# A change to a kernel

A Trainium2 kernel in Tile. Each change is traced through the code before it is run; then its result is given, and at the end why.

## The reference

~~~python
import numpy as np
import jax
import jax.numpy as jnp
def _softmax(x, axis=-1):
    return jax.nn.softmax(x, axis=axis)
def _gelu(x):
    return jax.nn.gelu(x, approximate=True)
def _silu(x):
    return jax.nn.silu(x)
def _sigmoid(x):
    return jax.nn.sigmoid(x)
def _layernorm(x, axis=-1, eps=1e-05):
    m = jnp.mean(x, axis=axis, keepdims=True)
    v = jnp.var(x, axis=axis, keepdims=True)
    return (x - m) / jnp.sqrt(v + eps)
def _scatter_add(tgt, idx, src, axis=0):
    return tgt.at[idx].add(src)
def _segment_sum(src, seg, n):
    return jax.ops.segment_sum(src, seg, n)
kernel_name = 'mk_gnn_preln_d1_gnn_r16_5f8bbf'
def setup_inputs(seed: int=0):
    np.random.seed(seed)
    _w = jnp.asarray
    def _rec_inputs():
        import jax
        import jax.numpy as jnp
        _gk = jax.random.key(seed)
        x = -0.0006008 + 1.001 * jax.random.normal(jax.random.fold_in(_gk, 1), (6250, 256), jnp.float32)
        src = jax.random.randint(jax.random.fold_in(_gk, 2), (100000,), 0, 6250, jnp.int32)
        dst = jnp.minimum((6250 * jax.random.uniform(jax.random.fold_in(_gk, 3), (100000,)) ** 2.0).astype(jnp.int32), 99999)
        _o = jnp.argsort(dst, stable=True)
        src = src[_o]
        dst = dst[_o]
        return (x, src, dst)
    x, src, dst = _rec_inputs()
    def _L0_gnn_setup():
        import jax, jax.numpy as jnp
        import numpy as np
        N_NODES = 625
        N_EDGES = 20000
        IN_F, HID_F, OUT_F = (256, 512, 256)
        def _glorot(key, shape):
            lim = np.sqrt(6.0 / (shape[0] + shape[1]))
            return jax.random.uniform(key, shape, jnp.float32, -lim, lim)
        def _sage_mean(h, src, dst, n, deg, W_self, W_neigh, b):
            msum = jax.ops.segment_sum(h[src], dst, num_segments=n)
            h_neigh = msum / jnp.clip(deg, 1.0)[:, None]
            return h @ W_self + h_neigh @ W_neigh + b
        def _sage_pool(h, src, dst, n, deg, W_pool, b_pool, W_self, W_neigh, b):
            hp = jax.nn.relu(h @ W_pool + b_pool)
            hmax = jax.ops.segment_max(hp[src], dst, num_segments=n)
            hmax = jnp.where(deg[:, None] > 0, hmax, 0.0)
            return h @ W_self + hmax @ W_neigh + b
        def _sage_gcn(h, src, dst, n, deg, W_neigh, b):
            msum = jax.ops.segment_sum(h[src], dst, num_segments=n)
            h_neigh = (msum + h) / (deg + 1.0)[:, None]
            return h_neigh @ W_neigh + b
        key = jax.random.key(seed)
        ks = jax.random.split(key, 16)
        inp = {'features': jax.random.normal(ks[0], (N_NODES, IN_F), jnp.float32), 'edge_src': jax.random.randint(ks[1], (N_EDGES,), 0, N_NODES, jnp.int32), 'edge_dst': jax.random.randint(ks[2], (N_EDGES,), 0, N_NODES, jnp.int32), 'W1_self': _glorot(ks[3], (IN_F, HID_F)), 'W1_neigh': _glorot(ks[4], (IN_F, HID_F)), 'b1': jnp.zeros((HID_F,), jnp.float32), 'W2_pool': _glorot(ks[5], (HID_F, HID_F)), 'b2_pool': jnp.zeros((HID_F,), jnp.float32), 'W2_self': _glorot(ks[6], (HID_F, HID_F)), 'W2_neigh': _glorot(ks[7], (HID_F, HID_F)), 'b2': jnp.zeros((HID_F,), jnp.float32), 'W3_neigh': _glorot(ks[8], (HID_F, HID_F)), 'b3': jnp.zeros((HID_F,), jnp.float32), 'W4_self': _glorot(ks[9], (HID_F, HID_F)), 'W4_neigh': _glorot(ks[10], (HID_F, HID_F)), 'b4': jnp.zeros((HID_F,), jnp.float32), 'W_fc': _glorot(ks[11], (HID_F, OUT_F)), 'b_fc': jnp.zeros((OUT_F,), jnp.float32)}
        return inp
    _L0_gnn_all = _L0_gnn_setup()
    _L0_gnn_in = {k: v for k, v in _L0_gnn_all.items() if k in ('W1_self', 'W1_neigh', 'b1', 'W2_pool', 'b2_pool', 'W2_self', 'W2_neigh', 'b2', 'W3_neigh', 'b3', 'W4_self', 'W4_neigh', 'b4', 'W_fc', 'b_fc')}
    del _L0_gnn_all
    return {'x': x, 'src': src, 'dst': dst, 'L0_gnn_W1_self': _L0_gnn_in['W1_self'], 'L0_gnn_W1_neigh': _L0_gnn_in['W1_neigh'], 'L0_gnn_b1': _L0_gnn_in['b1'], 'L0_gnn_W2_pool': _L0_gnn_in['W2_pool'], 'L0_gnn_b2_pool': _L0_gnn_in['b2_pool'], 'L0_gnn_W2_self': _L0_gnn_in['W2_self'], 'L0_gnn_W2_neigh': _L0_gnn_in['W2_neigh'], 'L0_gnn_b2': _L0_gnn_in['b2'], 'L0_gnn_W3_neigh': _L0_gnn_in['W3_neigh'], 'L0_gnn_b3': _L0_gnn_in['b3'], 'L0_gnn_W4_self': _L0_gnn_in['W4_self'], 'L0_gnn_W4_neigh': _L0_gnn_in['W4_neigh'], 'L0_gnn_b4': _L0_gnn_in['b4'], 'L0_gnn_W_fc': _L0_gnn_in['W_fc'], 'L0_gnn_b_fc': _L0_gnn_in['b_fc']}
def reference(x, src, dst, L0_gnn_W1_self, L0_gnn_W1_neigh, L0_gnn_b1, L0_gnn_W2_pool, L0_gnn_b2_pool, L0_gnn_W2_self, L0_gnn_W2_neigh, L0_gnn_b2, L0_gnn_W3_neigh, L0_gnn_b3, L0_gnn_W4_self, L0_gnn_W4_neigh, L0_gnn_b4, L0_gnn_W_fc, L0_gnn_b_fc):
    import jax
    import jax.numpy as jnp
    def _L0_gnn_ref(features, edge_src, edge_dst, W1_self, W1_neigh, b1, W2_pool, b2_pool, W2_self, W2_neigh, b2, W3_neigh, b3, W4_self, W4_neigh, b4, W_fc, b_fc):
        import jax, jax.numpy as jnp
        import numpy as np
        N_NODES = 625
        N_EDGES = 20000
        IN_F, HID_F, OUT_F = (256, 512, 256)
        def _glorot(key, shape):
            lim = np.sqrt(6.0 / (shape[0] + shape[1]))
            return jax.random.uniform(key, shape, jnp.float32, -lim, lim)
        def _sage_mean(h, src, dst, n, deg, W_self, W_neigh, b):
            msum = jax.ops.segment_sum(h[src], dst, num_segments=n)
            h_neigh = msum / jnp.clip(deg, 1.0)[:, None]
            return h @ W_self + h_neigh @ W_neigh + b
        def _sage_pool(h, src, dst, n, deg, W_pool, b_pool, W_self, W_neigh, b):
            hp = jax.nn.relu(h @ W_pool + b_pool)
            hmax = jax.ops.segment_max(hp[src], dst, num_segments=n)
            hmax = jnp.where(deg[:, None] > 0, hmax, 0.0)
            return h @ W_self + hmax @ W_neigh + b
        def _sage_gcn(h, src, dst, n, deg, W_neigh, b):
            msum = jax.ops.segment_sum(h[src], dst, num_segments=n)
            h_neigh = (msum + h) / (deg + 1.0)[:, None]
            return h_neigh @ W_neigh + b
        n = features.shape[0]
        deg = jax.ops.segment_sum(jnp.ones(edge_dst.shape[0], features.dtype), edge_dst, num_segments=n)
        h = _sage_mean(features, edge_src, edge_dst, n, deg, W1_self, W1_neigh, b1)
        h = _sage_pool(h, edge_src, edge_dst, n, deg, W2_pool, b2_pool, W2_self, W2_neigh, b2)
        h = _sage_gcn(h, edge_src, edge_dst, n, deg, W3_neigh, b3)
        h = _sage_mean(h, edge_src, edge_dst, n, deg, W4_self, W4_neigh, b4)
        return h @ W_fc + b_fc
    h = jnp.maximum(_layernorm(x, axis=-1), 0.0)
    x = x + _L0_gnn_ref(h, src, dst, L0_gnn_W1_self, L0_gnn_W1_neigh, L0_gnn_b1, L0_gnn_W2_pool, L0_gnn_b2_pool, L0_gnn_W2_self, L0_gnn_W2_neigh, L0_gnn_b2, L0_gnn_W3_neigh, L0_gnn_b3, L0_gnn_W4_self, L0_gnn_W4_neigh, L0_gnn_b4, L0_gnn_W_fc, L0_gnn_b_fc)
    return x
_drawn_inputs = setup_inputs
def setup_inputs(seed=0):
    import zlib
    import numpy as np
    out = dict(_drawn_inputs(seed))
    spreads = {'L0_gnn_b1': (0.0, 0.1),
     'L0_gnn_b2_pool': (0.0, 0.1),
     'L0_gnn_b2': (0.0, 0.1),
     'L0_gnn_b3': (0.0, 0.1),
     'L0_gnn_b4': (0.0, 0.1),
     'L0_gnn_b_fc': (0.0, 0.1)}
    factors = {}
    for name, (base, spread) in spreads.items():
        noise = np.random.default_rng([zlib.crc32(name.encode()), seed]).standard_normal(out[name].shape)
        drawn = base * np.exp(spread * noise) if base else spread * noise
        out[name] = jnp.asarray(drawn.astype(out[name].dtype))
    for name, factor in factors.items():
        out[name] = (out[name] * factor).astype(out[name].dtype)
    return out
~~~

## The kernel

This version passes the check below. Parts that the changes do not touch are left out, as marked.

~~~python
import math
from contextlib import ExitStack, nullcontext
import concourse.bass as bass
import concourse.tile as tile
from concourse import mybir
from concourse.masks import make_identity
from concourse._compat import with_exitstack
F32 = mybir.dt.float32
BF16 = mybir.dt.bfloat16
F16 = mybir.dt.float16
F8 = mybir.dt.float8e4
I32 = mybir.dt.int32
AF = mybir.ActivationFunctionType
ALU = mybir.AluOpType
AX = mybir.AxisListType
PSUM = bass.MemoryType.PSUM
DRAM = bass.MemoryType.DRAM
P = 128
EPS = 1e-5
PAD = 8191
G = 4
# ... lines 22 to 28 stand in the diff
EARLY_AT = 250
def _edges_below(n, E, N):
    f = math.sqrt(min(n, N) / N)
    return E * f, Z_SIGMA * math.sqrt(E * f * (1.0 - f))
def _edges_between(lo, hi, E, N):
    p = math.sqrt(min(hi, N) / N) - math.sqrt(lo / N)
    return E * p + Z_SIGMA * math.sqrt(E * p * (1.0 - p))
@with_exitstack
def kernel_body(ctx, tc, *aps):
    nc = tc.nc
    keep = ctx.enter_context(tc.tile_pool(name="keep", bufs=1))
    bad = keep.tile([P, 8], F32, name="bad")
    nc.vector.memset(bad, 0.0)
    flag = []
    def settle(fp, pp):
        worst = fp.tile([P, 1], F32, name="worst")
        nc.vector.tensor_reduce(worst, bad, AX.X, ALU.max)
        ones = fp.tile([P, P], F32, name="ones_f")
        nc.vector.memset(ones, 1.0)
        pw = pp.tile([P, 1], F32, name="pw_f")
        nc.tensor.matmul(pw, ones, worst, start=True, stop=True)
        odd = fp.tile([P, 1], F32, name="odd")
        nc.vector.tensor_scalar(odd, pw, 1.0, None, op0=ALU.min)
        oddI = fp.tile([P, 1], I32, name="oddI")
        nc.vector.tensor_copy(oddI, odd)
        flag.append(nc.values_load(oddI[:1, :1], min_val=0, max_val=1))
    fast_path(tc, bad, settle, *aps)
    general = flag[0]
    with tc.If(general > 0):
        general_path(tc, *aps)
@with_exitstack
def fast_path(
    ctx, tc, bad, settle, x, src, dst,
    W1_self, W1_neigh, b1, W2_pool, b2_pool, W2_self, W2_neigh, b2,
    W3_neigh, b3, W4_self, W4_neigh, b4, W_fc, b_fc, out,
):
    nc = tc.nc
    N, FI = x.shape
    E = src.shape[0]
    FH = W1_self.shape[1]
    FO = W_fc.shape[1]
    NT = (N + P - 1) // P
    NFULL = N // P
    NREM = N - NFULL * P
    NP = NT * P
    T = (E + P - 1) // P
    EP = T * P
    KI = FI // P
    KH = FH // P
    LG = 7
    assert NT % LG == 0 and FO == FI and 2 * FO == FH and E % 16 == 0 and sum(BLOCKS) == T
    JR = (T + P - 1) // P
    EX = JR * P * P
    NG = (T + G - 1) // G
    g_of = []
    for d in range(NT):
        m, s = _edges_below(d * P, E, N)
        m1, s1 = _edges_below((d + 1) * P, E, N)
        g0 = int(max(0.0, m - s) // (G * P)) if d else 0
        g1 = NG - 1 if d == NT - 1 else min(NG - 1, int((m1 + s1) // (G * P)))
        g_of.append((g0, g1))
    JC = g_of[HUB[0]][0] * G // P
    offs = [0]
    for tb in BLOCKS:
        offs.append(offs[-1] + tb * P)
    NB = len(BLOCKS)
    b_of = []
    for d in range(NT):
        m, s = _edges_below(d * P, E, N)
        m1, s1 = _edges_below((d + 1) * P, E, N)
        lo, hi = max(0.0, m - s) if d else 0.0, m1 + s1
        bl = [b for b in range(NB) if offs[b + 1] > lo and (offs[b] < hi or b == 0)]
        if d == NT - 1 and NB - 1 not in bl:
            bl.append(NB - 1)
        b_of.append((bl[0], bl[-1]))
    H1, H3, H4 = HUB
    WT, WT2 = P // WIN, P // WIN2
    NW1 = WT * H1
    NW = NW1 + WT2 * (H4 - H1)
    NC = 4
    assert H1 <= H3 <= H4 and NW1 == P and NW + 1 <= NC * P
    first_of = [w * WIN if w < NW1 else H1 * P + (w - NW1) * WIN2 for w in range(NW + 1)]
    k_of = [math.ceil(_edges_between(lo, hi, E, N) / P) for lo, hi in zip(first_of, first_of[1:])]
    assert all(p >= q for p, q in zip(k_of[:NW1], k_of[1:NW1])) and set(k_of[NW1:]) == {1}
# ... lines 113 to 123 left out
    assert EX >= E + k_of[0] * P + P
# ... lines 125 to 132 left out
    assert all(tb % 2 == 0 for tb in BLOCKS)
# ... lines 134 to 143 left out
    with tc.tile_pool(name="pads", bufs=1) as pp:
        npad = EX - E
        assert npad % 32 == 0
# ... lines 147 to 181 left out
    LOOKS = ((0, 13), (13, 25), (25, 37), (37, NT))
# ... lines 183 to 189 left out
    at = 0
    for g0, g1 in g_of:
        m_at.append(at)
        at += g1 - g0 + 1
# ... lines 194 to 200 left out
    def bank(pool, tag, name, shape=None, bufs=None):
        t = pool.tile([P, FH], F32, tag=one_tag.get(id(pool), tag), name=name, **({"bufs": bufs} if bufs else {}))
        if shape is None:
            return t
        n = math.prod(shape)
# ... lines 206 to 296 left out
    def build_narrow(d, keys, pool, psb, copies):
# ... lines 298 to 300 left out
        for v in range(WT2):
# ... lines 302 to 315 left out
            def run(v=v):
# ... lines 317 to 323 left out
                nc.tensor.matmul(pb[:, i * NT : (i + 1) * NT, :].rearrange("p s c -> p (s c)"),
                                 held["hs", v // 4][:, v % 4, :], held.pop(("hm", v)),
# ... lines 326 to 333 left out
                def look(n):
                    s0, s1 = LOOKS[n]
                    at = NW1 + len(LOOKS) * (d - H1) + n
                    many = pool.tile([P, 13, P], BF16, name="many", bufs=1)
                    nc.scalar.activation(many[:, : s1 - s0, :], A[:, s0:s1, :], AF.Relu,
                                         bias=less, accum_out=most[:, at : at + 1])
                if i == 1:
                    for f in copies[:2]:
                        f()
                    del copies[:2]
                    copies.insert(0, copy)
                    if v == WT2 - 1:
                        copies.extend(lambda n=n: look(n) for n in range(len(LOOKS)))
# ... lines 347 to 349 left out
    class Hub:
        def __init__(self, work=(), look=LOOK):
            self.look = look
            self.work, self.hot_at = [], []
            self.done = 0
            self.hot = 0
            self.passed = 0
            self.add(work)
        def add(self, work):
            for w in work:
                if isinstance(w, tuple) and w[0]:
                    self.hot_at.append(len(self.work))
                elif not isinstance(w, tuple):
                    w = (None, w)
                self.work.append(w)
        def left(self):
            return len(self.work) - self.done
        def rest(self):
            at = set(self.hot_at[: self.hot])
            return [(None if i in at else w[0], w[1])
                    for i, w in enumerate(self.work) if i >= self.done]
        def advance(self, to):
            while self.done < min(to, len(self.work)):
                if self.work[self.done][0]:
                    self.passed += 1
                while self.hot < min(self.passed + self.look, len(self.hot_at)):
                    self.work[self.hot_at[self.hot]][0]()
                    self.hot += 1
                self.work[self.done][1]()
                self.done += 1
# ... lines 380 to 382 left out
    def sums(pool, psg, table, F, srcT, keyT, jb, h, done, deep, hub, wait=0, counts=0, todo=None, rest=0,
# ... lines 384 to 390 left out
        before = hub.done
# ... lines 392 to 403 left out
        for g in range(g_of[h][0], NG):
            pg = bank(psg, "pg", "pg", (2 * F if wide else F + counts,))
            n = min(G, T - g * G)
            for k in range(n):
# ... lines 408 to 425 left out
                at = j - j0 + 1
                if at > wait:
                    hub.advance(before + math.ceil((len(hub.work) - before) * (at - wait)
                                                   / (T - j0 - wait - rest)))
                while len(pair) < 2 and todo:
                    pair.append([todo.pop(0), 0])
                for i, t in enumerate(list(pair)):
# ... lines 433 to 435 left out
                    if next(t[0], None) is None:
                        pair.remove(t)
                if aside and next(aside[0], None) is None:
                    aside.pop(0)
            for d in range(h, NT):
# ... lines 441 to 451 left out
                if g == g1:
                    todo.append(done(d, acc.pop(d)))
        while aside:
            for _ in aside.pop(0):
# ... lines 456 to 552 left out
    made = Hub(build(0, As[0], (sk1, mk1, 0), bpool, psb1, part0))
    with ExitStack() as pro:
# ... lines 555 to 601 left out
        def inverse(g):
            mv, sd = norms.pop(g)
# ... lines 604 to 606 left out
        def scaled(g):
            i0, LG = groups[g]
            xt = xts[g]
            mv, rs = norms.pop(g)
# ... lines 611 to 733 left out
        def window_turn(b):
            got = wrows.pop(b)
# ... lines 736 to 742 left out
        def window_put(b):
            mk, pt = mk1 if b < RB1 // P else mkR, turned.pop(b)
# ... lines 745 to 772 left out
        def flip_put(i):
            r, put, c0, n = parts_e[i]
            nc.vector.tensor_copy(
                put[:, c0 * P : (c0 + n) * P],
                flipped.pop(i)[:, :n, :].rearrange("p a b -> p (a b)"),
# ... lines 778 to 856 left out
        def rows_of_dst(g):
# ... lines 858 to 878 left out
            elif g == 5:
                begins_put(0, W1, pas.pop(0))
# ... lines 881 to 885 left out
            if g == 8:
                begins_put(W1, RB, pas.pop(1))
# ... lines 888 to 903 left out
            if g >= 13:
                made.advance(made.done + 2)
        with tc.manual_schedule(engines={mybir.EngineType.DVE}):
# ... lines 907 to 917 left out
            for g in range(len(groups)):
# ... lines 919 to 929 left out
                if g >= 3:
                    next(steps, None)
# ... lines 932 to 936 left out
    with ExitStack() as on:
# ... lines 938 to 941 left out
        wk = on.enter_context(tc.tile_pool(name="fl1", bufs=2))
# ... lines 943 to 946 left out
        def own_ahead():
            for d in range(AHEAD, NT):
                pt = bank(pst, "pt", "pt_o", (2 * KI, P))
                for k in range(KI):
                    for part in range(3):
                        c = part * FI + k * P
                        nc.tensor.matmul(pt[:, k, :], Z1[:, d, c : c + P], ident_b,
                                         start=(part == 0), stop=(part == 2))
                t = wk.tile([P, KI, P], F32, name="tho", bufs=1)
                nc.scalar.copy(t, pt[:, :KI, :])
                nc.sync.dma_start(tab_t[d][:, : KI * P].rearrange("p (k n) -> p k n", n=P), t)
                yield 1
                yield 1
                ph = bank(psm, "pm", "pm_o")
                for k in range(KI):
                    nc.tensor.matmul(ph, t[:, k, :], Wa[:, k, :], start=(k == 0),
                                     stop=(k == KI - 1))
                    yield 1
                own1[d] = wk.tile([P, FH], F32, name=f"own{d}", bufs=1)
                nc.vector.tensor_add(own1[d], ph, crow)
                yield 1
                yield 1
        def done1(d, acc):
            r = rmean[:, d : d + 1]
            nc.vector.tensor_copy(deg[:, d : d + 1], acc[:, FI : FI + 1])
            nc.vector.tensor_scalar_max(r, acc[:, FI : FI + 1], 1.0)
            nc.vector.reciprocal(r, r)
            o = only[:, d : d + 1]
            nc.vector.tensor_scalar(o, acc[:, FI + 1 : FI + 2], float(P), None, op0=ALU.mult)
            nc.vector.tensor_add(o, o, acc[:, FI + 2 : FI + 3])
            m1 = wk.tile([P, FI], F32, name="m1")
            nc.scalar.activation(m1, acc[:, :FI], AF.Copy, scale=r)
            yield 1
            yield 1
            yield 1
            pt = bank(pst, "pt", "pt_m", (2 * KI, P))
            h0 = KI if d >= AHEAD else 0
            if not h0:
                for k in range(KI):
                    for part in range(3):
                        c = part * FI + k * P
                        nc.tensor.matmul(pt[:, k, :], Z1[:, d, c : c + P], ident_b,
                                         start=(part == 0), stop=(part == 2))
            for k in range(KI):
                nc.tensor.transpose(pt[:, KI + k, :], m1[:, k * P : (k + 1) * P], ident)
            th = wk.tile([P, 2 * KI, P], F32, name="th")
            nc.scalar.copy(th[:, h0:, :], pt[:, h0:, :])
            nc.sync.dma_start(tab_t[d][:, h0 * P :].rearrange("p (k n) -> p k n", n=P),
                              th[:, h0:, :])
            yield 1
            yield 1
            yield 1
            yield 1
            ph = bank(psm, "pm", "pm_hp")
            if not h0:
                for k in range(KI):
                    nc.tensor.matmul(ph, th[:, k, :], Wa[:, k, :], start=(k == 0), stop=False)
            yield 1
            while d >= NT - 3 and not ended:
                yield 1
            with behind(ended):
                for k in range(KI):
                    nc.tensor.matmul(ph, th[:, KI + k, :], Wb[:, k, :], start=bool(h0 and k == 0),
                                     stop=(k == KI - 1))
            hp = wk.tile([P, FH], F32, name="hpf")
            nc.vector.tensor_add(hp, ph, own1[d] if h0 else crow)
            nc.scalar.activation(hp, hp, AF.Relu)
            nc.sync.dma_start(tab_p[d * P : (d + 1) * P, :], hp)
        todo = []
        As.append(wk.tile([P, NT, P], F8, name="A1", bufs=1))
        builds = [None] + [build(d, As[d % 2], (sk1, mk1, 0), bpool, psb1) for d in range(1, H1)]
        denses = [dense(range(NT), lambda s, A=As[d % 2]: A[:, s, :], h0_row, FI, psd,
                        lambda acc, d=d: todo.append(done1(d, acc)), extra=3)
                  for d in range(H1)]
        work = []
        for d in range(H1):
            work += merged(denses[d], builds[d + 1]) if d + 1 < H1 else denses[d]
        hub = Hub(made.rest() + work)
        sums(wk, psg, tab_h, FI, srcT, keyT, JC * P, H1, done1, 14, hub, counts=3, todo=todo, rest=24,
             aside=[own_ahead(), tail_checks(wk), segments()])
# ... lines 1027 to 1033 stand in the diff
        nc.vector.tensor_sub(exc, inc, deg)
        diff = t(P)
        nc.gpsimd.iota(diff, pattern=[[1, P]], base=0, channel_multiplier=-1,
                       allow_small_or_imprecise_dtypes=True)
        nc.vector.tensor_scalar(diff, diff, 0.0, None, op0=ALU.is_gt)
        ones = t(P)
        nc.vector.memset(ones, 1.0)
        ps = bank(psm, "pm", "ps_n", (NT,))
        nc.tensor.matmul(ps, ones, exc, start=True, stop=False)
        nc.tensor.matmul(ps, diff, deg, start=False, stop=True)
        nc.vector.tensor_copy(beg, ps)
        nc.vector.tensor_add(end, beg, deg)
        d1, has = t(), t()
        nc.vector.tensor_scalar(d1, deg, 1.0, None, op0=ALU.add)
        nc.vector.reciprocal(rgcn, d1)
        nc.vector.tensor_scalar(has, deg, 0.0, None, op0=ALU.is_gt)
        yield
        q, ok, pF, t_, off, lone = t(), t(), t(), t(), t(), t()
        nc.vector.tensor_scalar(lone, deg, 1.0, None, op0=ALU.is_equal)
        pI = t(NT, I32)
        for b, tb in reversed(list(enumerate(BLOCKS))):
            z = float(run_at[b] + kept[b] * P)
            nc.vector.tensor_scalar(q, end, float(offs[b + 1]), -1.0 - offs[b], op0=ALU.min,
                                    op1=ALU.add)
            nc.vector.scalar_tensor_tensor(ok, q, 0.0, has, op0=ALU.is_ge, op1=ALU.mult)
            nc.vector.scalar_tensor_tensor(ok, beg, float(offs[b + 1]), ok, op0=ALU.is_lt,
                                           op1=ALU.mult)
            nc.vector.tensor_mul(q, q, ok)
            yield
            nc.vector.tensor_scalar(pI, q, 1.0 / tb, None, op0=ALU.mult)
            nc.vector.tensor_copy(pF, pI)
            nc.vector.scalar_tensor_tensor(t_, pF, -float(tb), q, op0=ALU.mult, op1=ALU.add)
            nc.vector.tensor_scalar(off, t_, 0.0, None, op0=ALU.is_lt)
            nc.vector.tensor_sub(pF, pF, off)
            nc.vector.scalar_tensor_tensor(t_, off, float(tb), t_, op0=ALU.mult, op1=ALU.add)
            yield
            nc.vector.tensor_scalar(off, t_, float(tb), None, op0=ALU.is_ge)
            nc.vector.tensor_add(pF, pF, off)
            nc.vector.scalar_tensor_tensor(t_, off, -float(tb), t_, op0=ALU.mult, op1=ALU.add)
            yield
            kept_row(b, t_, pI, off)
            nc.vector.scalar_tensor_tensor(t_, t_, float(P), pF, op0=ALU.mult, op1=ALU.add)
            yield
            nc.vector.scalar_tensor_tensor(off, pF, float(tb), beg, op0=ALU.mult,
                                           op1=ALU.subtract)
            nc.vector.tensor_scalar(off, off, -float(offs[b]), None, op0=ALU.is_ge)
            if b:
                nc.vector.tensor_scalar(pF, pF, float(kept[b] * P + 1), None, op0=ALU.add)
                nc.vector.tensor_sub(pF, pF, t_)
                nc.vector.tensor_mul(pF, pF, off)
                nc.vector.tensor_add(t_, t_, pF)
            else:
                nc.vector.tensor_mul(off, off, ok)
                nc.vector.tensor_scalar(pF, pF, 1.0, None, op0=ALU.add)
                nc.vector.tensor_mul(pF, pF, off)
                nc.vector.tensor_scalar(pF, pF, -1.0, None, op0=ALU.add)
                for d in last_tiles:
                    lanes = bank(psm, "pm", "lanes", (P,))
                    nc.tensor.transpose(lanes, pF[:, d : d + 1].to_broadcast([P, P]), ident)
                    yield
                    takes[d] = pool.tile([P, P], F32, name=f"takes{d}", bufs=1)
                    nc.vector.tensor_scalar(takes[d], lanes, pidx, None, op0=ALU.is_equal)
            yield
            nc.vector.tensor_scalar(t_, t_, float(run_at[b]), None, op0=ALU.add)
            nc.vector.tensor_sub(off, only, t_)
            nc.vector.tensor_mul(off, off, lone)
            nc.vector.tensor_add(t_, t_, off)
            nc.vector.tensor_scalar(t_, t_, -z, None, op0=ALU.add)
            nc.vector.tensor_mul(t_, t_, ok)
            nc.vector.tensor_scalar(rows_of[b], t_, z, None, op0=ALU.add)
            yield
        for k in range(4):
            over = t()[:1, :]
            nc.vector.memset(over, 0.0)
            if k % 2:
                nc.vector.tensor_tensor(over[:, H1 : NT - 1], lim[:, k, H1 : NT - 1],
                                        beg[:1, H1 + 1 :], op=ALU.is_lt)
            else:
                nc.vector.tensor_tensor(over[:, H1:], lim[:, k, H1:], beg[:1, H1:], op=ALU.is_gt)
            nc.vector.tensor_reduce(bad[:1, 4 + k : 5 + k], over, AX.X, ALU.max)
# ... lines 1114 to 1133 left out
    with tc.tile_pool(name="fl2c", bufs=1) as ck, ExitStack() as late:
# ... lines 1135 to 1190 left out
        wk = late.enter_context(tc.tile_pool(name="fl2", bufs=2))
# ... lines 1192 to 1258 left out
        def last_done2(d):
# ... lines 1260 to 1286 left out
            first = total(d, 0)
# ... lines 1288 to 1297 left out
            nc.vector.tensor_tensor(hT, hT, turned(first, "pt_last"), op=ALU.max)
# ... lines 1299 to 1327 left out
            for t in tots[1:]:
                nc.vector.tensor_tensor(hm, hm, t, op=ALU.max)
            yield
            pt = bank(pst, "pt", "pt_hTf", (KH, P))
            for j in range(KH):
                nc.tensor.transpose(pt[:, j, :], hm[:, j * P : (j + 1) * P], ident)
            yield
            hT = wk.tile([P, KH, P], F32, name="hTf")
            nc.scalar.copy(hT, pt)
            yield
            pm = bank(psm, "pm", "pm_prf")
            for k in range(KI):
                nc.tensor.matmul(pm, th[:, k, :], usA[:, k, :], start=(k == 0), stop=False)
            yield
            for k in range(KI):
                nc.tensor.matmul(pm, th[:, KI + k, :], usB[:, k, :], start=False, stop=False)
            yield
            for c in range(KH):
                nc.tensor.matmul(pm, hT[:, c, :], un[:, c, :], start=False, stop=(c == KH - 1))
                if c == 1:
                    yield
            yield
            yield
            yield
            r3 = row_parts(d)
            hi, mid, lo = (r3[:, i * FH : (i + 1) * FH] for i in range(3))
            nc.scalar.copy(hi, pm)
            yield
            while d == last_begun and not last_turn:
                yield
            with behind(last_turn):
                nc.tensor.matmul(pm, minus_b, hi, start=False, stop=True, skip_group_check=True)
            yield
            nc.scalar.copy(mid, pm)
            yield
            with behind(last_turn):
                nc.tensor.matmul(pm, minus_b, mid, start=False, stop=True, skip_group_check=True)
            yield
            nc.scalar.copy(lo, pm)
            nc.scalar.dma_start(tab_r[d * P : (d + 1) * P, :], r3)
            if EARLY[0] <= d < EARLY[1]:
                ready.append((d, r3))
                if len(ready) == BATCH or d == EARLY[0]:
                    early_products()
            yield
        BATCH = 4
        ready = []
        early = Hub()
        early_pool = []
        summed = []
        def take_sums():
            while summed:
                add3(*summed.pop(0))
        def early_products():
            batch = dict(ready)
            ss = sorted(batch)
            ready.clear()
            for d in range(H3):
                got = {}
                def load(d=d, got=got):
                    got[0] = early_pool[0].tile([P, BATCH, P], F8, name="ae", bufs=16)
                    nc.sync.dma_start(got[0][:, : len(ss), :].bitcast(BF16),
                                      tab_a[d, :, ss[0] : ss[-1] + 1, :])
                work = dense(ss, lambda s, got=got: got[0][:, s - ss[0], :],
                             lambda s: batch[s], FH, psd, lambda v, d=d: summed.append((d, v)),
                             own=d)
                def then(w):
                    take_sums()
                    w()
                early.add([(load, work[0])] + [lambda w=w, i=i: then(w) if i == len(work) - 2 else w()
                                               for i, w in enumerate(work[1:])])
        todo = []
        for _ in chains():
            pass
        finding = node_rows(wk, psm)
        for _ in range(7):
            next(finding)
        steps = products2(wpool)
        copies = []
        first, rest = (
# ... lines 1408 to 1414 stand in the diff
            n = rows.shape[1]
            nc.sync.dma_start(
                runs[b][r0 * P : (r0 + n) * P, :].rearrange("(g p) f -> p g f", p=P), rows)
        tiles, begun2, begun_at = [], 0, 0
        ends = []
        now = []
        at = 0
        for b in reversed(range(NB)):
            tb = BLOCKS[b]
            t0 = offs[b] // P
            run = psr.tile([P, FH], F32, name="run")
            for s0 in range(0, tb, G2):
                X = (xmore if at // G2 % 2 else xpool).tile([P, G2, FH], F32, name="X2")
                for k in range(G2):
                    t = t0 + s0 + k
                    nc.gpsimd.indirect_dma_start(
                        out=X[:, k, :], out_offset=None, in_=tab_p,
                        in_offset=bass.IndirectOffsetOnAxis(ap=srcI[:, t : t + 1], axis=0),
                    )
                    row, st = X[:, k, :], same[:, t : t + 1]
                    if s0 + G2 >= tb:
                        step(row, X[:, 0, :] if k else run, st, row)
                        if k:
                            stored(b, s0 // 2, X)
                    elif k == 0 and s0:
                        step(run, run, st, row)
                    elif k:
                        held = run if s0 else X[:, 0, :]
                        if s0 == 0:
                            step(run, held, st, row)
                        step(X[:, 0, :], row, st, held)
                        if s0:
                            step(run, run, st, row)
                        stored(b, s0 // 2, X[:, :1, :])
                    at += 1
                    if at > 8:
                        next(steps, None)
                        if todo and next(todo[0], 0) == 0:
                            todo.pop(0)
                    if at >= 130 and at % 12 == 0:
                        next(finding, None)
                    if at == MADE_AT:
                        for _ in steps:
                            pass
                        top.close()
                        early_pool.append(
# ... lines 1461 to 1469 stand in the diff
                        for _ in finding:
                            pass
                    if b == 0 and not tiles and not ends and last_tiles and at >= T - 14:
                        now += [last_done2(d) for d in last_tiles]
                        last_tiles.clear()
                    if s0 + k > 2 and ends and next(ends[0], 0) == 0:
                        ends.pop(0)
                        tiles += [d for d in reversed(range(NT)) if b_of[d][0] == last_b]
                    if (tiles and not (b and ends) and at >= begun_at + (11 if b else 7)
                            and begun2 < NT * (at - FIRST_AT) / (T - 36 - FIRST_AT)):
                        begun_at = at
                        now.append(done2(tiles.pop(0)))
                        begun2 += 1
                    for g in list(now):
                        if next(g, 0) == 0:
                            now.remove(g)
            end = carry(b, X[:, 1, :])
            next(end)
            ends.append(end)
            last_b = b
        for _ in end:
            pass
        now += [last_done2(d) for d in last_tiles]
        now += [done2(d) for d in tiles]
        while now:
            for g in list(now):
                if next(g, 0) == 0:
                    now.remove(g)
        for f in copies:
            f()
        early.advance(len(early.work))
        take_sums()
        nc.vector.tensor_scalar(most[:, :NW1], most[:, :NW1], less, None, op0=ALU.add)
        nc.vector.tensor_reduce(bad[:, 3:4], most, AX.X, ALU.max)
        nc.vector.tensor_scalar(bad[:, 3:4], bad[:, 3:4], 0.0, None, op0=ALU.is_gt)
    upto2.close()
    def stream(pool, chunks):
        got = {}
        where = {(d, s): i for i, (d, s0, s1) in enumerate(chunks) for s in range(s0, s1)}
        def load(i):
            if i >= len(chunks):
                return
            d, s0, s1 = chunks[i]
            got[i] = pool.tile([P, 7, P], F8, name="ac", bufs=5)
            t = got[i][:, : s1 - s0, :]
            nc.scalar.dma_start(t.bitcast(BF16), tab_a[d, :, s0:s1, :])
        for i in range(4):
            load(i)
        def block(d, s):
            i = where[d, s]
            if s == chunks[i][1]:
                load(i + 4)
            return got[i][:, s - chunks[i][1], :]
        return block
    def resident(pool, table, F, s0, s1):
        zt = pool.tile([P, s1 - s0, 3 * F], BF16, name=f"zt{s0}", bufs=1)
        nc.sync.dma_start(zt, table[s0 * P : s1 * P, :].rearrange("(c p) f -> p c f", p=P))
        return {s: zt[:, s - s0, :] for s in range(s0, s1)}
    with ExitStack() as on:
        psd = on.enter_context(tc.tile_pool(name="psd3", bufs=2, space=PSUM))
        psg = on.enter_context(tc.tile_pool(name="psg3", bufs=3, space=PSUM))
# ... lines 1531 to 1538 stand in the diff
        with tc.tile_pool(name="fl3", bufs=2) as wk:
            def done3(d, acc):
                q = wk.tile([P, FH], F32, name="q", bufs=2)
                if d < H3:
                    nc.vector.tensor_add(q, acc, acc3[d])
                    nc.vector.scalar_tensor_tensor(q, q, rgcn[:, d : d + 1], qrow,
                                                   op0=ALU.mult, op1=ALU.add)
                else:
# ... lines 1547 to 1553 stand in the diff
                        yield 1
                        yield 1
                    own = bank(psm, "pm", "pm_own")
                    for part in range(3):
                        nc.tensor.matmul(own, ident_b, z[:, part * FH : (part + 1) * FH],
                                         start=(part == 0), stop=(part == 2))
                    yield 1
                    nc.vector.tensor_add(acc, acc, own)
                    nc.vector.scalar_tensor_tensor(q, acc, rgcn[:, d : d + 1], qrow,
                                                   op0=ALU.mult, op1=ALU.add)
                q3 = Z4[d] if d in Z4 else wk.tile([P, 3 * FO], BF16, name="q3")
                parts(q[:, FO:], FO, q3)
                nc.sync.dma_start(tab_s[d * P : (d + 1) * P, :], q3)
                nc.sync.dma_start(xq[d * P : (d + 1) * P, :], q[:, :FO])
                yield 1
            late = ((0, KEPT), (EARLY[1], 44), (44, NT))
            Z3 = {s: kept_rows[:, s, :] for s in range(KEPT)}
            with tc.issue_after(kept_stores[-1].ins):
                for s0, s1 in late[1:]:
                    Z3.update(resident(wk, tab_r, FH, s0, s1))
            block = stream(wk, [(d, s0, s1) for d in range(H3) for s0, s1 in late])
            todo = []
            work = []
            for d in range(H3):
                work += dense([s for s0, s1 in late for s in range(s0, s1)], lambda s, d=d: block(d, s), lambda s: Z3[s], FH, psd,
                              lambda acc, d=d: todo.append(done3(d, acc)), own=d)
            sums(wk, psg, tab_r, FH, srcE, keyE, jb, H3, done3, 11, Hub(work), wait=14, todo=todo,
                 rest=12)
        settle(zk, on.enter_context(tc.tile_pool(name="flp", bufs=1, space=PSUM)))
        with tc.tile_pool(name="fl4", bufs=2) as wk:
            def done4(d, acc):
                n = P if d < NFULL else NREM
                xr = wk.tile([P, FI], F32, name="xr4", bufs=3)
                nc.scalar.dma_start(xr[:n, :], x[d * P : d * P + n, :])
                q = wk.tile([P, FO], F32, name="q4", bufs=3)
                nc.scalar.dma_start(q[:n, :], xq[d * P : d * P + n, :])
                yield 1
                yield 1
                yield 1
                nc.vector.tensor_add(xr[:n, :], xr[:n, :], q[:n, :])
                for c in range(0, acc.shape[1], FO):
                    nc.vector.scalar_tensor_tensor(xr[:n, :], acc[:n, c : c + FO],
                                                   rmean[:n, d : d + 1], xr[:n, :],
                                                   op0=ALU.mult, op1=ALU.add)
                nc.sync.dma_start(out[d * P : d * P + n, :], xr[:n, :])
            order = [*z4_kept, *z4_late]
            block = stream(zk, [(d, *c) for d in (0, 1) for c in z4_kept]
                           + [(d, *c) for d in (0, 1) for c in z4_late]
                           + [(d, *c) for d in range(2, H4) for c in order])
            todo = []
            parts4 = []
            for d in range(H4):
                parts4.append(dense([s for s0, s1 in order for s in range(s0, s1)],
                                    lambda s, d=d: block(d, s), lambda s: Z4[s], FO, psd,
                                    lambda acc, d=d: todo.append(done4(d, acc)), wide=True))
            nk = sum(s1 - s0 for s0, s1 in z4_kept)
            hub = Hub([w for d in (0, 1) for w in parts4[d][:nk]]
                      + [w for d in (0, 1) for w in parts4[d][nk:]]
                      + [w for p in parts4[2:] for w in p])
            hub.advance(2 * nk)
            for s0, s1 in z4_late:
                Z4.update(resident(wk, tab_s, FO, s0, s1))
            sums(wk, psg, tab_s, FO, srcE, keyE, jb, H4, done4, 14, hub, wait=4, todo=todo,
                 rest=8, wide=True)
@with_exitstack
def general_path(
    ctx: ExitStack,
    tc: tile.TileContext,
    x: bass.AP,
    src: bass.AP,
    dst: bass.AP,
    W1_self: bass.AP,
    W1_neigh: bass.AP,
    b1: bass.AP,
    W2_pool: bass.AP,
    b2_pool: bass.AP,
    W2_self: bass.AP,
    W2_neigh: bass.AP,
    b2: bass.AP,
    W3_neigh: bass.AP,
# ... lines 1634 to 1640 left out
):
# ... lines 1642 to 1644 left out
    FH = W1_self.shape[1]
    FO = W_fc.shape[1]
    NT = (N + P - 1) // P
    NFULL = N // P
    NREM = N - NFULL * P
    T = (E + P - 1) // P
# ... lines 1651 to 1657 left out
    assert NT % LG == 0 and FO == FI and 2 * FO == FH and 0 < ELAST <= T
# ... lines 1659 to 1683 left out
    before = const.tile([P, P], F32, name="before")
    nc.vector.tensor_scalar(before, diff, 0.0, None, op0=ALU.is_gt)
# ... lines 1686 to 1698 left out
    with tc.tile_pool(name="edges", bufs=1) as ep:
# ... lines 1700 to 1704 left out
        def load_edges(tl, v, first, last_n):
            nc.sync.dma_start(
                tl[: P - 1, :],
                v[first : first + (P - 1) * T].rearrange("(p t) -> p t", t=T),
            )
            a = first + (P - 1) * T
# ... lines 1711 to 1939 left out
    def total(pool, run, i, F, bufs=6):
# ... lines 1941 to 2040 left out
    def node_rows():
        with tc.tile_pool(name="nr", bufs=1) as np_:
# ... lines 2043 to 2068 left out
            has = np_.tile([P, NT], F32, name="has")
# ... lines 2070 to 2174 left out
~~~

## The check

Each version is built for the chip and then run in the instruction-level simulator with its race detector on. The run must end, and the outputs must be finite and agree with the reference within bounds. A version can fail by a data race, a semaphore race, a deadlock, NaN or inf, wrong values, a read of memory that it has not written, or a refusal by the build. The simulator fills memory that was never written with NaN and refuses most reads of bytes that still belong to an earlier tile. Tile gives a tile its slot at its first write; tiles of one tag take their slots in the order in which the code first writes them, while other ready work may be reordered; a deadlock over slots is found when the kernel is built.

## Change 1, to the kernel above

~~~diff
--- before.py
+++ after.py
@@ -22,7 +22,7 @@
 BLOCKS = (52, 100, 220, 180, 130, 100)
 Z_SIGMA = 5.0
 WIN, WIN2 = 8, 4
-HUB = (8, 16, 18)
+HUB = (8, 18, 18)
 EARLY = (6, 38)
 MADE_AT = 64
 FIRST_AT = 112
@@ -1027,7 +1027,7 @@
     layer1.close()
     def node_rows(pool, psm):
         def t(w=NT, dt=F32):
-            return pool.tile([P, w], dt, name="nr%d" % next(names))
+            return pool.tile([P, w], dt, name="nr%d" % next(names), bufs=1)
         names = iter(range(99))
         inc, exc, end, beg = t(), t(), t(), t()
         nc.vector.tensor_tensor_scan(inc, deg, deg, 0.0, op0=ALU.add, op1=ALU.max)
@@ -1408,7 +1408,8 @@
             [w for d in ds for w in build_narrow(d, (skR, mkR, RB1), wk, psb, copies)]
             for ds in (range(H1, H3), range(H3, H4))
         )
-        hub = Hub(first + rest, 12)
+        assert not rest
+        hub = Hub(first, 12)
         def step(put, held, st, row):
             nc.vector.scalar_tensor_tensor(put, held, st, row, op0=ALU.mult, op1=ALU.max)
         def stored(b, r0, rows):
@@ -1461,9 +1462,8 @@
                             top.enter_context(tc.tile_pool(name="early3", bufs=1)))
                     if at <= EARLY_AT:
                         hub.advance(math.ceil(len(first) * max(0, at - 16) / (EARLY_AT - 16)))
-                    else:
-                        hub.advance(len(first) + math.ceil(
-                            len(rest) * (at - EARLY_AT) / (T - 100 - EARLY_AT)))
+                    if copies and not hub.left():
+                        copies.pop(0)()
                     early.advance(early.done + math.ceil(
                         early.left() / max(1, min(32, T - 24 - at))))
                     if b == 0 and s0 == 0 and k == 0:
@@ -1531,8 +1531,8 @@
         psm = on.enter_context(tc.tile_pool(name="psm3", bufs=2, space=PSUM))
         zk = on.enter_context(tc.tile_pool(name="fz4", bufs=1))
         Z4 = {}
-        z4_kept = ((13, 20), (20, 27), (27, 34), (34, 41), (41, 45))
-        z4_late = ((0, 7), (7, 13), (45, NT))
+        z4_kept = ((13, 20), (20, 27), (27, 34), (34, 41), (41, 44))
+        z4_late = ((0, 7), (7, 13), (44, NT))
         for s0, s1 in z4_kept:
             zt = zk.tile([P, s1 - s0, 3 * FO], BF16, name=f"zt{s0}", bufs=1)
             Z4.update({s: zt[:, s - s0, :] for s in range(s0, s1)})
@@ -1547,7 +1547,7 @@
                     if d in Z3:
                         z = Z3[d]
                     else:
-                        z = wk.tile([P, 3 * FH], BF16, name="zown", bufs=2)
+                        z = wk.tile([P, 3 * FH], BF16, name="zown", bufs=1)
                         with tc.issue_after(kept_stores[-1].ins):
                             nc.sync.dma_start(z, tab_r[d * P : (d + 1) * P, :])
                         yield 1
~~~

### Trace

**1. Hunks in order.**
- `HUB` (8,16,18) becomes (8,18,18): H1=8, H3=18, H4=18. This touches the windows, `early_products`, `acc3`, layer 3's `sums` and its `range(H3)` loops.
- `node_rows`' `t()` gains `bufs=1` in pool `fl2`.
- `assert not rest`; the hub takes `first` only.
- The branch for `at > EARLY_AT` is replaced by a drain of `copies`, one per trip.
- Chunk tables: `z4_kept` ends at 44 and `z4_late` starts its last range at 44.
- `zown` goes from two slots to one.

**2. Do the constants and asserts still hold?** WT = 16 and WT2 = 32. NW1 = 16·8 = 128 = P. NW = 128 + 32·(18−8) = 448, and 449 ≤ 512. H1 ≤ H3 ≤ H4 holds with equality. `first_of`, `k_of` and the `most` columns use only H1 and H4, so they are unchanged. `range(18, 18)` is empty, so `rest` is `[]` and `assert not rest` is true.

**3. Is every narrow block still built?** `first` covers d = 8..17, the same list in the same order as `first + rest` before. At at=250 the target is `ceil(len(first)*234/234)`, which is all of it; at at=249 it is just short. The hub's look of 12 crosses d=15 to 16 exactly as it did inside one list. Only the pace is higher, so no window is lost.

**4. Can the drained `copies` lose or misplace work?** During the hub, each `i == 1` removes up to two entries, runs them, and puts the new `copy` at the front; at v=31 four looks are added. The new line runs only with `not hub.left()`, so from at=250 no producer is left to `insert` into the list. `copies.pop(0)()` removes what it runs, and the final `for f in copies` runs the remainder, so nothing runs twice. The backlog is one copy and a handful of looks, gone by about at=260. Each look writes its own `most` column before `tensor_reduce(bad[:, 3:4], most, ...)`.

**5. Does an early load of `tab_a[16]` or `tab_a[17]` come before its store?** This is the sharpest question, because `early_products` now runs `for d in range(18)`, and DRAM that was not yet written would be read.
- T = 782 and the blocks run in reverse. Block 5 ends at at=100 and block 4 at at=230.
- offs[5] = 682·128 = 87296. For d=38 the lower bound is about 88218−510 = 87708, above 87296, so d=38..48 belong to block 5. For d=37 the mean is about 87050, below it. The first eleven tiles (48..38) thus lie outside EARLY = (6,38).
- d=37 is the twelfth. It needs 11 < 49·(at−112)/634, hence at ≥ 255, and `begun_at + 11` spaces the next ones. A batch needs 37, 36, 35 and 34 to be finished, so it forms near at=300.
- `load` runs only from `early.advance` after that. The hub ended at at=250 and the backlog by about 260.

The statements of the store and its DMA are among the omitted lines of `build_narrow`, but both the hub and the copies have been issued before any load. Tile orders the DRAM read behind that write. The timing closes this.

**6. Are sums for d=16 and 17 counted once?** Early takes s = 6..37 in batches of four: 37..34 down to 9..6, the last triggered by `d == EARLY[0]`. Late takes (0,KEPT), (38,44), (44,49). KEPT's value is not printed; d=16 and 17 see the same split as d=0..15, so no block is special to them. The self row, `own=d`, for d=16 and 17 falls in an early batch, and in `done3` the `d < H3` branch adds `acc3[d]` and skips the separate `own` product. The self term is counted once. The allocation of `acc3` is left out; the printed reader uses `acc3[d]` for d < H3.

**7. The edge pass of layer 3.** `sums(..., jb, H3, ...)` starts at `g_of[18][0]`. Layer 4 already passes the same `jb`, `srcE` and `keyE` with H4=18, so this start is within what those tables cover. Destinations 16 and 17 come from dense blocks instead. `dense` accumulates in `psd`, whose printed size is still two banks, and PSUM needs no more.

**8. `ae` slots.** Eighteen loads per batch share 16 slots. Each load is released by that d's products, which precede later loads' use in list order, and the hub's look spaces them as it did across batches already (16 per batch, eight batches). No load waits on a product that itself waits on that load.

**9. `node_rows` with one slot.** Each `t()` draws a fresh name `nr0`, `nr1`, and so on, so each tag holds a single tile, and `node_rows` is instantiated once. The second slot was never used. `pF`, `off` and `t_` are rewritten in place, which is a tracked dependence and not slot reuse. About 17 small rows of 196 bytes plus two of 512 are freed, near 4.3 KiB or more.

**10. `zown` with one slot: a deadlock?** `pair` may hold two `done3` generators, and the second one's DMA takes the slot that the first one's matmuls read. That DMA then waits for those matmuls. Do they wait on it? They need the first `z`, `ident_b` and a `pm` bank; `psm3` has two. The first generator's `own` bank is taken first, and its reader `tensor_add(acc, acc, own)` needs nothing of the second. First writes of the tag keep code order, and the other ready work can pass a blocked DMA in Tile's schedule. `issue_after(kept_stores[-1].ins)` points to an earlier store. There is no cycle, only a delay.

**11. Z4 chunks.** Kept: 13..43 (31 blocks). Late: 0..6, 7..12, 44..48. Every s in 0..48 occurs once. d=44 is no longer in `Z4`, so `done3` uses `q3` and stores it to `tab_s`; `resident(wk, tab_s, FO, 44, 49)` reads it after layer 3's stores. Chunk length 5 fits the 7-wide `ac`. `nk` = 31 is computed, and `order` and `stream` use the same tuples, so `got[i]` lookups match.

**12. Space.** If `acc3` grows by two [P, 512] fp32 rows, that is 4096 bytes. Layer 2 gives back about 4.3 KiB (step 9). Layer 3 gives back 1536 (one Z4 block) plus 3072 (`zown`) = 4608. Layer 4 moves 1536 bytes between pools. The full totals cannot be formed, but the savings of layers 2 and 3 offset the addition there; layer 4 shows none. Which pool holds `acc3` is not visible, a residual risk of refusal.

**13. Weighing.** No fault was followed to a failure. The riskiest new access is the early read of `tab_a[17]`, closed by `hub.advance(math.ceil(len(first) * ...))` finishing at 250 while the first batch can form only well after 255. The forecast is a pass; the remaining risk is space for the two larger accumulators, then slots.

Verdict before the run: it passes the check (chance of passing: 82 in 100).

### Result

The version passed the check. It also gave the right result on a Trainium2 chip.

## Why change 1 passed

A near version produced NaN or inf:

~~~text
NonfiniteError: tab_a_69 has 32768 nan elements, 100%
~~~

From that version to this one:

~~~diff
--- before.py
+++ after.py
@@ -1463,4 +1463,6 @@
                     if at <= EARLY_AT:
                         hub.advance(math.ceil(len(first) * max(0, at - 16) / (EARLY_AT - 16)))
+                    if copies and not hub.left():
+                        copies.pop(0)()
                     early.advance(early.done + math.ceil(
                         early.left() / max(1, min(32, T - 24 - at))))
~~~

The place most easily broken is the tail of `copies`. In `build_narrow`, each `i == 1` step runs two entries, `del copies[:2]`, then puts in the newest `copy`; after the last window of a tile four looks are added. So the last tile, d=17, ends with work still queued and no later tile to flush it. With `HUB = (8, 18, 18)`, `early_products` loads `tab_a[d, ...]` for `range(H3)`, now d=17 too. `if copies and not hub.left(): copies.pop(0)()` runs that tail from about at=250, while the first batch (37..34) forms near 300, so the store is traced before the load.

The near version lacks only those two lines. Its `copies` then wait for `for f in copies`, after the loop, while `early.advance` loads during it. The message fits: one load of four blocks is 128·4·64 = 32768 bf16 elements, all NaN. It is likely the first batch's load for d=17; the message names neither, and the store's own line is left out.

The starting kernel was safe: it loaded only d=0..15, and tile 16 flushed tile 15's entries.

The rule, in straight code (no `For_i` back edge between them): a read must be traced after the write it needs, since there Tile orders a read behind writes already traced.

The trace in hindsight. Steps 4 and 5 decided it: "no producer is left to `insert` into the list", then the first load placed after 255. Recounted: 49·(at−112)/634 passes 11 at at=255; d=38 starts at 88218−510 = 87708, above 87296. Step 5 rests on left-out lines for the store, and says so; step 12 assumes that `acc3` grows by two rows; step 8 leans on `look`, whose default `LOOK` is not printed. The pass settles the space doubt and the `ae` and `zown` slot doubts for the build. Step 13 names the pacing of the hub as the closing line; the drain in step 4 is equally needed, as the near run shows.

To carry over. When a change moves the last producer of a deferred work list ahead of a reader, check that something still empties the list before that reader is traced, since the flush by a following tile is gone.
